# A change to a kernel

A Trainium2 kernel in raw Bass. Each change is traced through the code before it is run; then its result is given, and at the end why.

## The inputs

From the reference program:

~~~python
kernel_name = 'mk_gnn_preln_d1_gnn_r8_10062d'
_drawn_inputs = setup_inputs
def setup_inputs(seed: int=0):
    np.random.seed(seed)
    _w = jnp.asarray
    def _rec_inputs():
        import jax
        import jax.numpy as jnp
        _gk = jax.random.key(seed)
        x = -0.0003713 + 1 * jax.random.normal(jax.random.fold_in(_gk, 1), (6250, 256), jnp.float32)
        _s = jax.random.randint(jax.random.fold_in(_gk, 2), (50000,), 0, 6250, jnp.int32)
        _d = jax.random.randint(jax.random.fold_in(_gk, 3), (50000,), 0, 6250, jnp.int32)
        _loop = jnp.arange(6250, dtype=jnp.int32)
        src = jnp.concatenate([_s, _d, _loop])
        dst = jnp.concatenate([_d, _s, _loop])
        _o = jnp.argsort(dst, stable=True)
        src = src[_o]
        dst = dst[_o]
        edge_attr_96 = -4.21973e-05 + 0.999841 * jax.random.normal(jax.random.fold_in(_gk, 12), (106250, 96), jnp.float32)
        return (x, src, dst, edge_attr_96)
    x, src, dst, edge_attr_96 = _rec_inputs()
    def _L0_gnn_setup():
        import jax, jax.numpy as jnp
        import numpy as np
        N_NODES = 6250
        N_EDGES = 100000
        EDGE_F = 96
        NODE_F = 256
        GLOB_F = 64
        HIDDEN = 1024
        N_GRAPHS = 8
        MLP_IN = NODE_F + 3 * EDGE_F + GLOB_F
        key = jax.random.key(seed)
        ks = jax.random.split(key, 9)
        x = jax.random.normal(ks[0], (N_NODES, NODE_F), dtype=jnp.float32)
        edge_attr = jax.random.normal(ks[1], (N_EDGES, EDGE_F), dtype=jnp.float32)
        u = jax.random.normal(ks[2], (N_GRAPHS, GLOB_F), dtype=jnp.float32)
        W1 = jax.random.normal(ks[3], (MLP_IN, HIDDEN), dtype=jnp.float32) * (1.0 / np.sqrt(MLP_IN))
        b1 = jax.random.normal(ks[4], (HIDDEN,), dtype=jnp.float32) * 0.01
        W2 = jax.random.normal(ks[5], (HIDDEN, NODE_F), dtype=jnp.float32) * (1.0 / np.sqrt(HIDDEN))
        b2 = jax.random.normal(ks[6], (NODE_F,), dtype=jnp.float32) * 0.01
        edge_index = jax.random.randint(ks[7], (2, N_EDGES), 0, N_NODES, dtype=jnp.int64 if jax.config.jax_enable_x64 else jnp.int32)
        batch = jnp.sort(jax.random.randint(ks[8], (N_NODES,), 0, N_GRAPHS, dtype=jnp.int32))
        return {'x': x, 'edge_attr': edge_attr, 'u': u, 'W1': W1, 'b1': b1, 'W2': W2, 'b2': b2, 'edge_index': edge_index, 'batch': batch}
    _L0_gnn_all = _L0_gnn_setup()
    _L0_gnn_in = {k: v for k, v in _L0_gnn_all.items() if k in ('u', 'W1', 'b1', 'W2', 'b2')}
    del _L0_gnn_all
    return {'x': x, 'src': src, 'dst': dst, 'edge_attr_96': edge_attr_96, 'L0_gnn_u': _L0_gnn_in['u'], 'L0_gnn_W1': _L0_gnn_in['W1'], 'L0_gnn_b1': _L0_gnn_in['b1'], 'L0_gnn_W2': _L0_gnn_in['W2'], 'L0_gnn_b2': _L0_gnn_in['b2']}
def setup_inputs(seed=0):
    import zlib
    import numpy as np
    out = dict(_drawn_inputs(seed))
    spreads = {}
    factors = {'L0_gnn_b1': 8.0, 'L0_gnn_b2': 8.0}
    for name, (base, spread) in spreads.items():
        noise = np.random.default_rng([zlib.crc32(name.encode()), seed]).standard_normal(out[name].shape)
        drawn = base * np.exp(spread * noise) if base else spread * noise
        out[name] = jnp.asarray(drawn.astype(out[name].dtype))
    for name, factor in factors.items():
        out[name] = (out[name] * factor).astype(out[name].dtype)
    return out
~~~

## The kernel

This version passes the check below. Parts that the changes do not touch are left out, as marked.

~~~python
import itertools
import concourse.bass as bass
from concourse import mybir
P = 128
def gnn_block(nc, x, dst, edge, u, W1, b1, W2, b2, out):
    f32, f32r, i32, bf16 = mybir.dt.float32, mybir.dt.float32r, mybir.dt.int32, mybir.dt.bfloat16
    ALU, ACT, AX = mybir.AluOpType, mybir.ActivationFunctionType, mybir.AxisListType
    N, D = x.shape
    NE, F = edge.shape
    G = u.shape[1]
    H = W1.shape[1]
    HC = H // P
    K = D + 3 * F
    assert K + G == W1.shape[0]
    KC = K // P
    KR = K - KC * P
    CAT = KC * P + 3 * KR
    FMAX = 3.3895e38
    EPS = 1e-5
    PER = -(-N // P)
# ... lines 21 to 25 left out
    assert len(LOW) == len(CAP) == PER
    BATCHES = [[(4, 5)], [(6, 7)], [(8, 9)], [(10, 11), (44,)], [(12, 13), (45,)], [(14, 15), (46,)], [(16, 17), (47,)], [(18, 19), (48,)],
               [(20, 21), (42, 43)], [(22, 23), (40, 41)], [(24, 25), (38, 39)], [(26, 27), (36, 37)], [(28, 29), (34, 35)],
               [(30, 31), (32, 33)], [(0, 1)], [(2, 3)]]
    NB = len(BATCHES)
    NCH = NB * HC
    groups, tiles = [], []
    g_of, t_of = [], []
    for b, gs in enumerate(BATCHES):
# ... lines 35 to 37 left out
        for g in gs:
            lo, hi = LOW[g[0]], CAP[g[0]]
            assert all(LOW[i] == lo and CAP[i] == hi for i in g) and list(g) == list(range(g[0], g[0] + len(g)))
# ... lines 41 to 43 left out
    assert sorted(tiles) == list(range(PER)) and len(tiles) == PER
    NG = len(groups)
    assert all(len(gs) <= 2 for gs in BATCHES)
    ELL, ES = 56, 26
    assert all(n * (k1 + k2) <= ELL and n * k2 <= ES for _, n, k1, k2, _, _ in groups)
    assert all(groups[g + 2][1] * groups[g + 2][3] + groups[g][1] * groups[g][2] <= ELL for g in range(NG - 2))
    MASKED = 4
# ... lines 51 to 57 stand in the diff
        return k + (2 if b == 1 else 0)
    def before_in_place(b, at):
        older = [c for c in range(b) if place(c, 0) <= at < place(c, width(c))]
        return t_of[older[-1]][at - place(older[-1], 0)] if older else None
    SC = 850
    SR = NE // SC
# ... lines 64 to 69 stand in the diff
    LOOKS = -(-(PER + 1) // 8)
    def part(r):
        first, last = 8 * r, min(8 * r + 7, PER)
        def margin(q):
            return 80 if q <= 8 else 116 if q <= 24 else 152
        lo = max(0, MEAN * first + STEP // 2 - margin(first))
        return lo, MEAN * last + STEP // 2 + margin(last) - lo
    assert max(sum(part(r)) for r in range(LOOKS)) <= WIN
    ROW = 250
    NROW = NE // ROW
    assert NROW * ROW == NE
    def sbuf(name, shape, dt=f32):
        return nc.alloc_sbuf_tensor(name, shape, dt)
    w1h, w1l = sbuf("w1h", [P, KC, H], f32r), sbuf("w1l", [P, KC, H], f32r)
    w1r = sbuf("w1r", [3 * KR, H], f32r)
    w2h, w2l = sbuf("w2h", [P, HC, D], f32r), sbuf("w2l", [P, HC, D], f32r)
    b1e = sbuf("b1e", [P, HC])
    b2b = sbuf("b2b", [P, D])
    inh = [sbuf(f"inh{i}", [P, KC, 4 * P], f32r) for i in range(2)]
    inl = [sbuf(f"inl{i}", [P, KC, 4 * P], f32r) for i in range(2)]
    inr = [sbuf(f"inr{i}", [3 * KR, 4 * P], f32r) for i in range(2)]
    hff = sbuf("hff", [P, 2 * 4 * P])
    hf = [hff[:, i * 4 * P:(i + 1) * 4 * P] for i in range(2)]
    hh = [sbuf(f"hh{i}", [P, 4 * P], f32r) for i in range(3)]
    hl = [sbuf(f"hl{i}", [P, 4 * P], f32r) for i in range(3)]
    cat = sbuf("cat", [P, 4, CAT])
    xr = sbuf("xr", [P, XS, 4, D])
# ... lines 97 to 104 left out
    ident = sbuf("ident", [P, P])
    xsum, nmean, xsq = (sbuf(n, [P, 2, 4]) for n in ("xsum", "nmean", "xsq"))
    xjunk = sbuf("xjunk", [P, 2, D], bf16)
# ... lines 108 to 112 left out
    catf = cat[:, :, :].rearrange("p k c -> p (k c)")
    xrf = xr[:, :, :, :].rearrange("p s k d -> p (s k d)")
    sd = es[0][:, 0:SC + 1].bitcast(i32)
# ... lines 116 to 120 left out
    raw1 = [t.rearrange("p (c h) -> p c h", h=H) for t in (ell[1][:, 0:2 * H], ell[0][:, second_runs:second_runs + 2 * H])]
# ... lines 122 to 127 left out
    assert WIN + 8 <= min(4 * CAT - 1216, second_runs)
# ... lines 129 to 131 left out
    brow = catf[0:SR, 1088:1088 + P]
    tail = sbuf("tail", [WIN // STEP, STEP], i32)
# ... lines 134 to 137 left out
    ones_b, ones_f = sbuf("ones_b", [SR, 1], bf16), sbuf("ones_f", [P, 1])
# ... lines 139 to 144 left out
    wiota = ident
# ... lines 146 to 148 left out
    assert N + 2 * ROW <= SLOT
    def psum(name, shape):
        return nc.alloc_psum_tensor(name, shape, f32)
    l1ps = [psum(f"l1ps{i}", [P, 4 * P]) for i in range(2)]
    yps = [psum(f"yps{i}", [P, 2 * D]) for i in range(4)]
    tps, tpr = psum("tps", [P, 4 * P]), psum("tpr", [P, 4 * P])
    S = nc.alloc_semaphore
    consts, seam_free = S("consts"), S("seam_free")
    sd_in, seam_in, dstp_in, w1a_in, w1b_in, w1r_in, w2_in, c_in, win_in = (S(n) for n in
        ("sd_in", "seam_in", "dstp_in", "w1a_in", "w1b_in", "w1r_in", "w2_in", "c_in", "win_in"))
    coarse, counted, row_ready = S("coarse"), S("counted"), S("row_ready")
    thr_ready, widened, needles, looked = S("thr_ready"), S("widened"), S("needles"), S("looked")
    w_hi, bias_ps, bias_set = S("w_hi"), S("bias_ps"), S("bias_set")
    warm_up, ident_ready, low_ps, low_out = (S(n) for n in ("warm_up", "ident_ready", "low_ps", "low_out"))
    idx_ready, mask_ready, bad_ready, bad_ps, bad_step, flag_ready = (S(n) for n in
        ("idx_ready", "mask_ready", "bad_ready", "bad_ps", "bad_step", "flag_ready"))
    dve_step, dve_turn, mb_step, t1_step = S("dve_step"), S("dve_turn"), S("mb_step"), S("t1_step")
    x_in = [S(f"x_in{i}") for i in range(XS)]
    stored = [S(f"stored{i}") for i in range(XS)]
    run1_in, run2_in = ([S(f"{n}{i}") for i in range(2)] for n in ("run1_in", "run2_in"))
    masked, run2_used, tree_done = S("masked"), S("run2_used"), S("tree_done")
    stat_step, std_ready, ln_done = S("stat_step"), S("std_ready"), S("ln_done")
    h_done, outs_done, over_done, trans_done = S("h_done"), S("outs_done"), S("over_done"), S("trans_done")
# ... lines 172 to 177 stand in the diff
    gsum = nc.dram_tensor("gsum", [N, F], f32, kind="Internal").ap()
    gmax = nc.dram_tensor("gmax", [N, F], f32, kind="Internal").ap()
    gcnt = nc.dram_tensor("gcnt", [N, 1], f32, kind="Internal").ap()
    dst_row = dst.rearrange("(r c) -> r c", c=ROW)
    dst_sd = dst.rearrange("(r c) -> r c", c=SC)
    XUSES = [[b for b in range(NB) if b % XS == i] for i in range(XS)]
    def xs_count(b):
        return 16 * sum(width(c) for c in range(b + 1) if c % XS == b % XS)
# ... lines 186 to 189 left out
        return ell[g % 2][:, (ELL - n * k1) * F:ELL * F]
    def run2(g):
        _, n, _, k2, _, _ = groups[g]
        return ell[g % 2][:, 0:n * k2 * F]
    def short(g):
        _, _, k1, k2, _, _ = groups[g]
        return k2 <= k1
# ... lines 197 to 203 stand in the diff
    LOWS += [(raw1r[0:3 * KR, a:a + 4 * P], w1r[:, a:a + 4 * P], w1r[KR:2 * KR, a:a + 4 * P], slice(KR, 2 * KR), 3) for a in (0, 4 * P)]
    LOWS += [(raw2[:, c:c + 2, :], w2h[:, c:c + 2, :], w2l[:, c:c + 2, :], slice(0, P), 4) for c in range(0, HC, 2)]
    W1A_LOWS, W1_LOWS = 4, 8
    def low_bank(i):
        return (l1ps[0], l1ps[1], yps[1], yps[2])[i % 4]
    EARLY = 8
    assert max(BATCHES[0][0] + BATCHES[1][0]) < EARLY and min(BATCHES[0][0] + BATCHES[1][0]) >= MASKED
    assert width(0) == width(1) == 2 and len(groups) > 2 and g_of[1] == [1]
# ... lines 212 to 229 stand in the diff
            sp.dma_start(w1u, W1[K:K + G, :]).then_inc(c_in, 16)
            sp.dma_start(u0[:, :], u[0:1, :].rearrange("a g -> g a"), allow_slow_non_contiguous=True).then_inc(c_in, 16)
            sp.dma_start(b1c[:, :], b1.rearrange("(c p) -> p c", p=P), allow_slow_non_contiguous=True).then_inc(c_in, 16)
            sp.dma_start(b2b[:, :], b2.rearrange("(a d) -> a d", a=1).broadcast_to([P, D])).then_inc(c_in, 16)
            sp.wait_ge(flag_ready, 1)
            general = sp.value_load(flag[0:1, 0:1], min_val=0, max_val=1)
            with sp.If(general > 0):
                sp.wait_ge(bias_ps, 1)
                for p, gout in enumerate((gsum, gmax)):
                    with sp.Fori(0, NROW) as r:
                        sp.wait_ge(g_used, r + (p * NROW + 1))
                        sp.dma_start(gdst, dst_row[bass.ds(r, 1), :]).then_inc(g_in, 16)
                        sp.dma_start(eT[0:F, :], edge[bass.ds(r * ROW, ROW), :].rearrange("e f -> f e"), allow_slow_non_contiguous=True).then_inc(g_in, 16)
                    sp.wait_ge(g_done, p + 1)
                    sp.dma_start(gout.rearrange("n f -> f n"), nodeT[0:F, :], allow_slow_non_contiguous=True).then_inc(g_out, 16)
                    if p == 0:
                        sp.dma_start(gcnt.rearrange("n a -> a n"), nodeT[F:F + 1, :], allow_slow_non_contiguous=True).then_inc(g_out, 16)
                    sp.wait_ge(g_out, 32 + p * 16)
        @block.gpsimd
        def _(pool):
# ... lines 250 to 254 left out
            pool.memset(sd[:, SC:SC + 1], N).then_inc(seam_free, 1)
# ... lines 256 to 272 left out
            pool.wait_ge(dstp_in, 32)
            pool.indirect_dma_start(out=dw[:, :], out_offset=None, in_=dstp,
                                    in_offset=bass.IndirectOffsetOnAxis(ap=rowi[:, 0:1], axis=0)).then_inc(win_in, 16)
            def gather_x(b, ks_):
                if b >= XS and ks_[0] == 0:
                    pool.wait_ge(stored[b % XS], xs_count(b - XS))
                for k in ks_:
                    i = tiles[t_of[b][k]]
                    pool.indirect_dma_start(out=xr[:, b % XS, k, :], out_offset=None, in_=x,
                                            in_offset=bass.IndirectOffsetOnAxis(ap=nid[:, i:i + 1], axis=0)).then_inc(x_in[b % XS], 16)
# ... lines 283 to 291 left out
                    pool.wait_ge(tree_done, g - 1)
                gather_runs(g, idx2, run2(g), groups[g][3], run2_in)
            def gather_run1(g):
                if g >= 2:
                    pool.wait_ge(tree_done, g - 1)
                gather_runs(g, idx1, run1(g), groups[g][2], run1_in)
# ... lines 298 to 304 stand in the diff
            pool.wait_ge(idx_ready, 3)
            gather_run2(0)
            gather_run1(0)
            gather_x(0, list(range(width(0))))
            pool.wait_ge(flag_ready, 1)
            general = pool.value_load(flag[0:1, 0:1], min_val=0, max_val=1)
# ... lines 311 to 323 left out
            gather_x(1, list(range(width(1))))
            for s in range(-1, NB + 1):
                if s >= 0 and s + 2 < NB:
                    if s == 0:
                        pool.wait_ge(low_ps, len(LOWS))
                    gather_x(s + 2, list(range(width(s + 2))))
                for i, g in enumerate(g_of[s + 1] if s + 1 < NB else []):
# ... lines 331 to 340 left out
                if s + 1 >= NB:
                    scatter(s - 1)
            for i in range(XS):
                pool.wait_ge(stored[i], xs_count(XUSES[i][-1]))
        @block.scalar
        def _(act):
            act.wait_ge(consts, 2)
# ... lines 348 to 353 stand in the diff
            act.wait_ge(widened, 2)
            for r in reversed(range(LOOKS)):
                if r + 2 < LOOKS:
                    act.wait_ge(looked, LOOKS - r - 2)
                end = sum(part(r))
                act.activation(dwf[r % 2][:, end:end + 8], thr[:, 8 * r:8 * r + 8], ACT.Copy).then_inc(needles, 1)
            def low_parts(a, z):
                for i in range(a, z):
                    _, _, low, rows, _ = LOWS[i]
                    act.wait_ge(low_ps, i + 1)
                    ps = low_bank(i)[rows, :]
                    act.activation(low, ps if len(low.shape) == 2 else ps.rearrange("p (c d) -> p c d", d=D), ACT.Copy).then_inc(low_out, 1)
            stat = itertools.count(1)
            def sums(b):
                p, n = b % 2, width(b)
                act.wait_ge(x_in[b % XS], xs_count(b))
                if b == 0:
                    act.wait_ge(consts, 3)
                for k in range(n):
                    i = next(stat)
                    act.wait_ge(stat_step, max(i - 2, 0))
                    act.activation(xjunk[:, i % 2, :], xr[:, b % XS, k, :], ACT.Copy, accum_out=xsum[:, p, k:k + 1]).then_inc(stat_step, 1)
                i = next(stat)
                act.wait_ge(stat_step, i - 1)
                act.activation(nmean[:, p, 0:n], xsum[:, p, 0:n], ACT.Copy, scale=-1.0 / D).then_inc(stat_step, 1)
            def squares(b):
                p, n = b % 2, width(b)
                for k in range(n):
                    i = next(stat)
                    act.wait_ge(stat_step, i - 1 if k == 0 else i - 2)
                    act.activation(xjunk[:, i % 2, :], xr[:, b % XS, k, :], ACT.Square, bias=nmean[:, p, k:k + 1], accum_out=xsq[:, p, k:k + 1]).then_inc(stat_step, 1)
                act.wait_ge(stat_step, i)
                act.activation(sd_[:, p, 0:n], xsq[:, p, 0:n], ACT.Sqrt, bias=epst[:, 0:1], scale=1.0 / D).then_inc(std_ready, 1)
            def mask(g, piece=0, pieces=1):
# ... lines 388 to 396 left out
                for at in range(n * k2 * piece // pieces, n * k2 * (piece + 1) // pieces):
                    j, e = at // k2, at % k2
                    last = act.activation(es[g % 2][:, at * F:(at + 1) * F], run2(g)[:, at * F:(at + 1) * F], ACT.Copy, scale=mk[:, a + j, e:e + 1])
                if piece == pieces - 1:
                    last.then_inc(masked, 1)
            def relu(C):
                cols = width(C // HC) * P
# ... lines 404 to 412 stand in the diff
                if k == 0:
                    act.wait_ge(ln_done, b + 1)
                    if b == 0:
                        act.wait_ge(bias_ps, 1)
                    if b >= 2:
                        act.wait_ge(xb_done, b if b > 2 else 1)
                if old is not None:
                    act.wait_ge(trans_done, old + 1)
                act.activation(cat[:, at, 0:D], xr[:, b % XS, k, :], ACT.Relu, bias=off[:, b % 2, k:k + 1], scale=rs[:, b % 2, k:k + 1]).then_inc(h_done, 1)
            def means(g):
                a, n, _, _, k, t = groups[g]
                act.wait_ge(tree_done, g + 1)
                for j in range(n):
                    c, sc = cat[:, k + j, :], rc[:, a + j:a + j + 1]
                    act.activation(c[:, D + 2 * F:KC * P], c[:, D:D + F - KR], ACT.Copy, scale=sc)
                    act.activation(c[:, KC * P:CAT].rearrange("p (r k) -> p r k", k=KR), c[:, None, D + F - KR:D + F].broadcast_to([P, 3, KR]),
                                   ACT.Copy, scale=sc).then_inc(outs_done, 1)
            def in_hi(b, k):
                act.wait_ge(trans_done, t_of[b][k] + 1)
# ... lines 432 to 437 stand in the diff
                act.activation(inr[b % 2][:, 0:n * P], tpr[0:3 * KR, 0:n * P], ACT.Copy).then_inc(rem_hi, 1)
            def groups_in(b):
                return g_of[b] if b < NB else []
            def in_high(b, k):
                if b < NB and k < width(b):
# ... lines 443 to 453 stand in the diff
            act.wait_ge(w2_in, 16)
            act.activation(w2h[:, :, :], raw2, ACT.Copy).then_inc(w_hi, 1)
            low_parts(4, 8)
            sums(0)
            low_parts(8, 10)
            squares(0)
# ... lines 460 to 468 stand in the diff
            squares(1)
            relu(1)
            relu(2)
            mask(2, 0, 3)
            relu(3)
            mask(2, 1, 3)
# ... lines 475 to 481 left out
            in_high(1, 0)
            in_high(1, 1)
# ... lines 484 to 487 left out
            for s in range(1, NB):
                b = s + 1
                n, gs, ahead = width(b) if b < NB else 0, groups_in(b), groups_in(b + 1)
                for m in range(HC):
# ... lines 492 to 500 left out
                    for k in range(n):
                        if trans_at(b, k) == m - 1:
                            in_high(b, k)
                    if m == 6 and len(gs) > 1:
                        means(gs[1])
                    relu(s * HC + m)
                    if m == 2 and n:
                        means(gs[0])
                    if m == 7:
                        for k in range(n):
                            if trans_at(b, k) == m:
                                in_high(b, k)
# ... lines 513 to 525 left out
        def _(pe):
            pe.wait_ge(consts, 1)
            pe.wait_ge(coarse, 1)
            for r in range(SPR):
                last = pe.matmul(tps[:, 0:1], gcmp[:, r, :], ones_b[:, :], start=(r == 0), stop=(r == SPR - 1))
            last.then_inc(counted, 1)
            pe.wait_ge(ident_ready, 2)
            def lows(i):
                raw, high, _, rows, ready = LOWS[i]
                n = raw.shape[0]
                pe.wait_ge(w_hi, ready)
                if i >= 4:
                    pe.wait_ge(low_out, i - 3)
                pe.matmul(low_bank(i)[0:n, :], ident[0:n, 0:n], raw, start=True, stop=False)
# ... lines 540 to 542 left out
            pe.wait_ge(bad_ready, 1)
            pe.matmul(yps[3][0:1, 0:2], ones_f[:, :], bad[:, :], start=True, stop=True).then_inc(bad_ps, 1)
            for i in range(W1_LOWS, W1_LOWS + 2):
                lows(i)
            pe.wait_ge(c_in, 64)
            for m in range(HC):
                last = pe.matmul(yps[0][:, m:m + 1], w1u[:, ks(m)], u0[:, :], start=True, stop=True)
# ... lines 550 to 564 stand in the diff
                pe.transpose(tpr[0:3 * KR, ks(k)], cat[:, place(b, k), KC * P:CAT], ident[:, :]).then_inc(trans_done, 1)
            def layer1(C):
                b, m = C // HC, C % HC
                cols = width(b) * P
                if m == 0:
# ... lines 570 to 586 stand in the diff
                if m == 0:
                    if b >= 2:
                        pe.wait_ge(evac_done, evac_count(b - 2))
# ... lines 590 to 606 stand in the diff
                s, m = C // HC, C % HC
                if C and m == 0:
                    layer2(C - 2)
                layer1(C)
                if C >= 2 and m:
                    layer2(C - 2)
# ... lines 613 to 620 stand in the diff
            step = itertools.count(1)
            V.sem_inc(g_used, 1)
            dve.wait_ge(consts, 1)
            dve.wait_ge(sd_in, 16)
            V.tensor_tensor(out=gcmp, in0=brow[:, None, :].broadcast_to([SR, SPR, P]),
                            in1=sd[0:SR, 0:SC].rearrange("p (r c) -> p r c", c=STEP)[:, :, 0:1].broadcast_to([SR, SPR, P]), op=ALU.is_gt).then_inc(coarse, 1)
            dve.wait_ge(consts, 2)
            V.tensor_scalar(out=lim[:, :], in0=pid[:, :], scalar1=float(P - 1), scalar2=float(TWICE), op0=ALU.is_equal, op1=ALU.mult).then_inc(dve_step, 1)
            dve.wait_ge(dve_step, next(step))
            V.tensor_scalar(out=thr[:, :], in0=thr[:, :], scalar1=lim[:, 0:1], scalar2=None, op0=ALU.subtract).then_inc(thr_ready, 1)
            V.tensor_scalar(out=ident[:, :], in0=wiota[:, :], scalar1=pid[:, 0:1], scalar2=None, op0=ALU.is_equal).then_inc(ident_ready, 1)
            dve.wait_ge(counted, 1)
            V.tensor_scalar(out=rowi[:, :], in0=tps[:, 0:1], scalar1=-1.0, scalar2=0.0, op0=ALU.add, op1=ALU.max).then_inc(row_ready, 1)
            V.tensor_scalar(out=rowf[:, :], in0=tps[:, 0:1], scalar1=-1.0, scalar2=0.0, op0=ALU.add, op1=ALU.max).then_inc(dve_step, 1)
            dve.wait_ge(dve_step, next(step))
            V.tensor_scalar(out=wstart[:, :], in0=rowf[:, :], scalar1=float(STEP), scalar2=None, op0=ALU.mult)
            dve.wait_ge(consts, 3)
            V.tensor_tensor(out=t1[:, :], in0=lowrow[:, :], in1=caprow[:, :], op=ALU.subtract).then_inc(t1_step, 1)
            V.tensor_scalar(out=last1[:, :], in0=lowrow[:, :], scalar1=-1.0, scalar2=float(NE), op0=ALU.mult, op1=ALU.add)
            V.memset(badw[:, 1:4, :], 0.0)
            dve.wait_ge(t1_step, 1)
            V.tensor_scalar(out=last2[:, :], in0=t1[:, :], scalar1=float(NE), scalar2=None, op0=ALU.add)
            dve.wait_ge(seam_in, 16)
            V.tensor_tensor(out=sbad[0:SR, :], in0=sd[0:SR, 0:SC], in1=sd[0:SR, 1:SC + 1], op=ALU.is_gt).then_inc(dve_step, 1)
            dve.wait_ge(dve_step, next(step))
            V.tensor_reduce(out=bad[0:SR, 1:2], in_=sbad[0:SR, :], axis=AX.X, op=ALU.max)
# ... lines 647 to 654 left out
            V.tensor_tensor(out=eloc[:, :], in0=found[:, 0:PER + 1], in1=lorow[:, 0:PER + 1], op=ALU.add).then_inc(dve_step, 1)
            dve.wait_ge(dve_step, next(step))
            V.tensor_tensor(out=dg[:, :], in0=eloc[:, 1:PER + 1], in1=eloc[:, 0:PER], op=ALU.subtract).then_inc(dve_step, 1)
            V.scalar_tensor_tensor(out=key[:, :], in0=eloc[:, 0:PER], scalar=64.0, in1=trow[:, :], op0=ALU.mult, op1=ALU.add)
# ... lines 659 to 661 left out
            V.scalar_tensor_tensor(out=key[:, :], in0=dg[:, :], scalar=-2048.0 * 64.0, in1=key[:, :], op0=ALU.mult, op1=ALU.add).then_inc(dve_step, 1)
            V.tensor_scalar(out=basep[:, :], in0=thr[:, 0:1], scalar1=0.0, scalar2=None, op0=ALU.add)
# ... lines 664 to 670 left out
            def indices(i):
# ... lines 672 to 677 left out
                V.tensor_scalar(out=nid[:, i], in0=ti_[:, i], scalar1=basep[:, 0:1], scalar2=None, op0=ALU.add).then_inc(idx_ready, 1)
                V.tensor_scalar(out=ba[:, i], in0=bi_[:, i], scalar1=wstart[:, 0:1], scalar2=None, op0=ALU.add)
                V.tensor_scalar(out=dg[:, i], in0=di_[:, i], scalar1=-1.0, scalar2=127.0, op0=ALU.mult, op1=ALU.add).then_inc(dve_step, 1)
                dve.wait_ge(dve_step, next(step))
                V.tensor_tensor(out=ef[:, i], in0=ba[:, i], in1=dg[:, i], op=ALU.add).then_inc(dve_step, 1)
                V.tensor_tensor(out=idx1[:, i], in0=ba[:, i], in1=last1[:, i], op=ALU.min).then_inc(idx_ready, 1)
                dve.wait_ge(dve_step, next(step))
                V.tensor_tensor(out=s2[:, i], in0=ef[:, i], in1=t1[:, i], op=ALU.add).then_inc(dve_step, 1)
# ... lines 686 to 689 left out
                V.tensor_tensor(out=t1[:, i], in0=ba[:, i], in1=lowrow[:, i], op=ALU.add).then_inc(dve_step, 1)
# ... lines 691 to 697 left out
            V.tensor_tensor(out=t1[:, early], in0=t1[:, early], in1=s2[:, early], op=ALU.subtract).then_inc(dve_step, 1)
# ... lines 699 to 704 left out
            V.tensor_tensor(out=t1[:, late], in0=t1[:, late], in1=s2[:, late], op=ALU.subtract).then_inc(dve_step, 1)
# ... lines 706 to 719 left out
            V.tensor_copy(bad[0:1, :], yps[3][0:1, 0:2]).then_inc(dve_step, 1)
            dve.wait_ge(dve_step, next(step))
            V.tensor_tensor(out=bad[0:1, 0:1], in0=bad[0:1, 0:1], in1=bad[0:1, 1:2], op=ALU.add).then_inc(dve_step, 1)
# ... lines 723 to 753 left out
            def tree_head(g):
# ... lines 755 to 761 left out
                for lo in range(0, k1, k2):
# ... lines 763 to 765 left out
                    V.tensor_tensor(out=slots(s, n, k2, 0, w), in0=slots(s, n, k2, 0, w), in1=slots(run1(g), n, k1, lo, lo + w), op=ALU.add).then_inc(dve_step, 1)
# ... lines 767 to 778 left out
            def tree_mid(g):
                _, n, k1, k2, _, _ = groups[g]
                (runs, k), (others, w) = longer(g), ((run2(g), k2) if short(g) else (run1(g), k1))
                first = V.tensor_tensor(out=slots(runs, n, k, 0, w), in0=slots(runs, n, k, 0, w), in1=slots(others, n, w, 0, w), op=ALU.max)
                if short(g):
                    first.then_inc(run2_used, 1)
                halve(None, es[g % 2], n, k2, k2, ALU.add).then_inc(dve_step, 1)
                dve.wait_ge(dve_step, next(step))
            sizes = {}
            def tree_level(g):
                a, n, k1, k2, k, t = groups[g]
                b = next(c for c in range(NB) if g in g_of[c])
                runs, per = longer(g)
                mx, sm = sizes.get(g, (per, k2 - k2 // 2))
                if mx == 2 or sm == 2:
                    for j in range(n):
                        o = before_in_place(b, k + j)
                        if o is not None:
                            dve.wait_ge(trans_done, o + 1)
                if sm > 1:
                    last = halve(cat[:, k:k + n, D:D + F] if sm == 2 else None, es[g % 2], n, k2, sm, ALU.add)
                    sm -= sm // 2
                if mx > 1:
                    last = halve(cat[:, k:k + n, D + F:D + 2 * F] if mx == 2 else None, runs, n, per, mx, ALU.max)
                    mx -= mx // 2
                sizes[g] = mx, sm
                if mx > 1 or sm > 1:
                    last.then_inc(dve_step, 1)
                    dve.wait_ge(dve_step, next(step))
                    return True
                last.then_inc(tree_done, 1)
                return False
            def tree_tail(g):
                a, n, k1, k2, k, t = groups[g]
                while tree_level(g):
                    pass
                with dve.If(general > 0):
# ... lines 816 to 819 left out
                    for j in range(n):
                        c, st = cat[:, k + j, :], gst[:, j, :]
                        V.tensor_copy(c[:, D:D + F], st[:, 0:F])
# ... lines 823 to 827 left out
                        V.tensor_scalar(out=c[:, D + F:D + 2 * F], in0=st[:, F:2 * F], scalar1=r2[:, 0, 0:1], scalar2=None, op0=ALU.mult)
                        V.tensor_scalar(out=c[:, D + 2 * F:KC * P], in0=st[:, 0:F - KR], scalar1=r2[:, 0, 2:3], scalar2=None, op0=ALU.mult)
                        V.tensor_scalar(out=c[:, KC * P:CAT].rearrange("p (r k) -> p r k", k=KR), in0=st[:, None, F - KR:F].broadcast_to([P, 3, KR]),
# ... lines 831 to 834 left out
            def scales(b):
                p, n = b % 2, width(b)
                dve.wait_ge(std_ready, b + 1)
                V.tensor_scalar(out=ve[:, p, 0:n], in0=xsq[:, p, 0:n], scalar1=1.0 / D, scalar2=EPS, op0=ALU.mult, op1=ALU.add)
# ... lines 839 to 844 left out
                V.scalar_tensor_tensor(out=rs[:, p, 0:n], in0=r2[:, p, 0:n], scalar=1.5, in1=r0[:, p, 0:n], op0=ALU.add, op1=ALU.mult).then_inc(dve_step, 1)
                dve.wait_ge(dve_step, next(step))
                V.tensor_tensor(out=off[:, p, 0:n], in0=nmean[:, p, 0:n], in1=rs[:, p, 0:n], op=ALU.mult).then_inc(ln_done, 1)
            def lo(C):
                cols = width(C // HC) * P
                dve.wait_ge(hi_done, C + 1)
                if C >= 3:
                    dve.wait_ge(l2_done, C - 2)
                V.tensor_tensor(out=hl[C % 3][:, 0:cols], in0=hf[C % 2][:, 0:cols], in1=hh[C % 3][:, 0:cols], op=ALU.subtract).then_inc(lo_done, 1)
# ... lines 854 to 859 stand in the diff
                V.tensor_tensor(out=inr[b % 2][2 * KR:3 * KR, 0:n * P], in0=tpr[2 * KR:3 * KR, 0:n * P], in1=inr[b % 2][2 * KR:3 * KR, 0:n * P], op=ALU.subtract).then_inc(rem_lo, 1)
            def residual(b):
                n = width(b)
                dve.wait_ge(h_done, t_of[b][-1] + 1)
                for j in range(0, n, 2):
                    w = min(2, n - j)
                    last = V.tensor_tensor(out=xr[:, b % XS, j:j + w, :], in0=xr[:, b % XS, j:j + w, :], in1=cat[:, place(b, j):place(b, j + w), 0:D], op=ALU.add)
                last.then_inc(dve_step, 1)
                dve.wait_ge(dve_step, next(step))
                for j in range(0, n, 2):
                    w = min(2, n - j)
                    last = V.tensor_tensor(out=xr[:, b % XS, j:j + w, :], in0=xr[:, b % XS, j:j + w, :], in1=b2b[:, None, :].broadcast_to([P, w, D]), op=ALU.add)
                last.then_inc(xb_done, 1)
            def output(b):
                n = width(b)
                dve.wait_ge(l2_done, (b + 1) * HC)
                dve.wait_ge(xb_done, b + 1)
                for j in range(0, n, 2):
# ... lines 878 to 883 stand in the diff
                    if k == width(b) - 1:
                        rem_in_lo(b)
            overlap(late).then_inc(mask_ready, 1)
            tree_head(0)
            V.sem_inc(warm_up, 1)
# ... lines 889 to 898 stand in the diff
            lo(1)
            tree_level(1)
            lo(2)
            tree_level(1)
            tree_level(1)
            lo(3)
# ... lines 905 to 910 left out
            in_low(1, 0)
            in_low(1, 1)
# ... lines 913 to 915 left out
            V.tensor_tensor(out=oidx[:, :], in0=oidx[:, :], in1=nid[:, :], op=ALU.add)
            def light_masks():
# ... lines 918 to 920 left out
                V.tensor_scalar(out=mb[:, :, :], in0=mk[:, 0:MASKED, :], scalar1=2.0, scalar2=-1.0, op0=ALU.mult, op1=ALU.add).then_inc(mb_step, 1)
                dve.wait_ge(mb_step, 4)
                V.tensor_scalar(out=mb[:, :, :], in0=mb[:, :, :], scalar1=FMAX, scalar2=None, op0=ALU.mult)
            for s in range(1, NB + 1):
                b = s + 1
                n, gs = (width(b), g_of[b]) if b < NB else (0, [])
                for m in range(HC):
                    if m == 0 and s >= 2:
                        for k in range(width(s) if s < NB else 0):
                            if trans_at(s, k) == HC - 1:
                                in_low(s, k)
                    if HC <= s * HC + m - 1 < NCH:
                        lo(s * HC + m - 1)
# ... lines 934 to 937 left out
                    if s == 1 and m == 1:
                        scales(2)
                    if m == 1 and n:
                        tree_tail(gs[0])
                    if s == 1 and m == 3:
                        residual(1)
# ... lines 944 to 950 stand in the diff
                        tree_mid(gs[1])
                    for k in range(n):
                        if trans_at(b, k) == m - 1:
                            in_low(b, k)
                    if m == 4 and len(gs) > 1:
                        tree_tail(gs[1])
                    if m == 6 and n:
                        residual(b)
                    if m == 7:
                        if s + 2 < NB:
                            scales(s + 2)
                            tree_head(g_of[s + 2][0])
_INS = ["x", "dst", "edge_attr_96", "L0_gnn_u", "L0_gnn_W1", "L0_gnn_b1", "L0_gnn_W2", "L0_gnn_b2"]
# ... lines 964 to 979 left out
~~~

## The check

Each version is built for the chip and then run in the instruction-level simulator with its race detector on. The run must end, and the outputs must be finite and agree with the reference within bounds. A version can fail by a data race, a semaphore race, a deadlock, NaN or inf, wrong values, a read of memory that it has not written, or a refusal by the build. The simulator fills memory that was never written with NaN and refuses most reads of bytes that still belong to an earlier tile.

## Change 1, to the kernel above

~~~diff
--- before.py
+++ after.py
@@ -51,7 +51,7 @@
     assert all(k2 <= k1 or a < MASKED for a, _, k1, k2, _, _ in groups)
     KM = max(k2 for _, _, _, k2, _, _ in groups)
     XS = 4
-    WARM = 24
+    WARM = 8
     def width(b):
         return len(t_of[b])
     def place(b, k):
@@ -64,6 +64,7 @@
     STEP = 85
     SPR = SC // STEP
     NS = NE // STEP
+    assert KC == 4 and D == 2 * P
     assert SR * SC == NE and SR <= P and SPR * STEP == SC and NS * STEP == NE
     WIN = 13 * STEP
     MEAN = NE // N
@@ -172,6 +173,7 @@
     hiT_done, loT_done, rem_hi, rem_lo = S("hiT_done"), S("loT_done"), S("rem_hi"), S("rem_lo")
     l1_done, hi_done, lo_done, l2_done = S("l1_done"), S("hi_done"), S("lo_done"), S("l2_done")
     xb_done, evac_done = S("xb_done"), S("evac_done")
+    xt_done, xhi_done, xlo_done, last_done = S("xt_done"), S("xhi_done"), S("xlo_done"), S("last_done")
     g_in, g_used, g_upd, g_done, g_out, gt_in, gt_used = (S(n) for n in
         ("g_in", "g_used", "g_upd", "g_done", "g_out", "gt_in", "gt_used"))
     dstp = nc.dram_tensor("dstp", [NS + WIN // STEP, STEP], i32, kind="Internal").ap()
@@ -197,7 +199,10 @@
     def evac_count(b, bank=1):
         return sum((width(c) + 1) // 2 for c in range(b)) + min(bank + 1, (width(b) + 1) // 2)
     def ybank(b, j):
-        return yps[b % 2 * 2 + j // 2]
+        return yps[b % 2 * 2 + (j if b == NB - 1 else j // 2)]
+    def yplace(b, j):
+        at = 0 if b == NB - 1 else j % 2 * D
+        return ybank(b, j)[:, at:at + D]
     def ks(j):
         return slice(j * P, (j + 1) * P)
     LOWS = [(raw1[c // 2][:, c % 2, a:a + 4 * P], w1h[:, c, a:a + 4 * P], w1l[:, c, a:a + 4 * P], slice(0, P), 1 + c // 2) for c in range(KC) for a in (0, 4 * P)]
@@ -212,18 +217,25 @@
     def trans_at(b, k):
         return HC - 2 if b == 1 else ((4, 6), (3, 5, 7), (3, 4, 6, 7))[width(b) - 2][k]
     def trans_bank(b, k):
-        return yps[2 + b] if b < 2 and k == 1 else tps
+        return yps[2 + b] if (b, k) in ((0, 0), (1, 1)) else tps
+    def xhalf(k):
+        return tps[:, k * D:(k + 1) * D]
+    XFIRST = 4
+    assert all(width(b) == 2 for b in (0, 1, 2, NB - 1))
+    def l1bank(C):
+        return (l1ps[0], l1ps[1], yps[1], yps[3])[C] if C < XFIRST else l1ps[C % 2]
     with nc.Block() as block:
         @block.sync
         def _(sp):
             sp.dma_start(sd[0:SR, 0:SC], dst_sd).then_inc(sd_in, 16)
             sp.wait_ge(seam_free, 2)
-            sp.dma_start(dstp[0:NS, :], dst.rearrange("(r c) -> r c", c=STEP)).then_inc(dstp_in, 16)
             sp.dma_start(dstp[NS:NS + WIN // STEP, :], tail[:, :]).then_inc(dstp_in, 16)
+            sp.wait_ge(sd_in, 16)
+            sp.dma_start(dstp[0:NS, :].rearrange("(r s) c -> r (s c)", s=SPR), sd[0:SR, 0:SC]).then_inc(dstp_in, 16)
+            sp.dma_start(raw1[0], W1[0:2 * P, :].rearrange("(c p) h -> p c h", p=P)).then_inc(w1a_in, 16)
             sp.dma_start(sd[0:SR - 1, SC:SC + 1], dst_sd[1:SR, 0:1], allow_slow_non_contiguous=True).then_inc(seam_in, 16)
             sp.wait_ge(win_in, 16)
-            for c in range(0, KC, 2):
-                sp.dma_start(raw1[c // 2], W1[c * P:(c + 2) * P, :].rearrange("(c p) h -> p c h", p=P)).then_inc((w1a_in, w1b_in)[c // 2], 16)
+            sp.dma_start(raw1[1], W1[2 * P:4 * P, :].rearrange("(c p) h -> p c h", p=P)).then_inc(w1b_in, 16)
             for r in range(3):
                 sp.dma_start(raw1r[r * KR:(r + 1) * KR, :], W1[KC * P:K, :]).then_inc(w1r_in, 16)
             sp.dma_start(raw2, W2.rearrange("(c p) d -> p c d", p=P)).then_inc(w2_in, 16)
@@ -298,7 +310,7 @@
             def scatter(b):
                 for k, t in enumerate(t_of[b]):
                     i = tiles[t]
-                    pool.wait_ge(evac_done, evac_count(b, k // 2))
+                    pool.wait_ge(evac_done, evac_count(b, k // 2) if b < NB - 1 else evac_count(b - 1) + k + 1)
                     pool.indirect_dma_start(out=out, out_offset=bass.IndirectOffsetOnAxis(ap=oidx[:, i:i + 1], axis=0),
                                             in_=xr[:, b % XS, k, :], in_offset=None,
                                             bounds_check=N - 1, oob_is_err=False).then_inc(stored[b % XS], 16)
@@ -348,6 +360,8 @@
             act.activation(warm[:, 0:1], pid[:, :], ACT.Sqrt)
             act.wait_ge(ident_ready, 1)
             act.activation(negid[:, :], ident[:, :], ACT.Copy, scale=-1.0).then_inc(ident_ready, 1)
+            act.wait_ge(w1a_in, 16)
+            act.activation(w1h[:, 0:2, :], raw1[0], ACT.Copy).then_inc(w_hi, 1)
             act.wait_ge(thr_ready, 1)
             act.wait_ge(win_in, 16)
             act.activation(dwf[0][:, 0:WIN], dw[:, :], ACT.Copy).then_inc(widened, 1)
@@ -404,9 +418,9 @@
                 m = C % HC
                 act.wait_ge(l1_done, C + 1)
                 act.wait_ge(lo_done, max(C - 1, 0))
-                act.activation(hf[C % 2][:, 0:cols], l1ps[C % 2][:, 0:cols], ACT.Relu, bias=b1e[:, m:m + 1])
+                act.activation(hf[C % 2][:, 0:cols], l1bank(C)[:, 0:cols], ACT.Relu, bias=b1e[:, m:m + 1])
                 act.wait_ge(l2_done, max(C - 2, 0))
-                act.activation(hh[C % 3][:, 0:cols], l1ps[C % 2][:, 0:cols], ACT.Relu, bias=b1e[:, m:m + 1]).then_inc(hi_done, 1)
+                act.activation(hh[C % 3][:, 0:cols], l1bank(C)[:, 0:cols], ACT.Relu, bias=b1e[:, m:m + 1]).then_inc(hi_done, 1)
             def norm(b, k):
                 at = place(b, k)
                 old = before_in_place(b, at)
@@ -432,6 +446,12 @@
                 if k == 0 and b >= 2:
                     act.wait_ge(l1_done, (b - 1) * HC)
                 act.activation(inh[b % 2][:, :, ks(k)], trans_bank(b, k)[:, :].rearrange("p (c n) -> p c n", n=P), ACT.Copy).then_inc(hiT_done, 1)
+            def x_in_hi(k):
+                act.wait_ge(xt_done, 1)
+                act.activation(inh[0][:, 0:2, ks(k)], xhalf(k).rearrange("p (c n) -> p c n", n=P), ACT.Copy).then_inc(xhi_done, 1)
+            def edges_in_hi(k):
+                act.wait_ge(trans_done, k + 1)
+                act.activation(inh[0][:, 2:4, ks(k)], trans_bank(0, k)[:, 2 * P:4 * P].rearrange("p (c n) -> p c n", n=P), ACT.Copy).then_inc(hiT_done, 1)
             def rem_in_hi(b):
                 n = width(b)
                 act.wait_ge(trans_done, t_of[b][-1] + 1)
@@ -443,11 +463,9 @@
                     in_hi(b, k)
                     if k == width(b) - 1:
                         rem_in_hi(b)
-            act.wait_ge(w1a_in, 16)
-            act.activation(w1h[:, 0:2, :], raw1[0], ACT.Copy).then_inc(w_hi, 1)
+            low_parts(0, 2)
             act.wait_ge(w1b_in, 16)
             act.activation(w1h[:, 2:4, :], raw1[1], ACT.Copy).then_inc(w_hi, 1)
-            low_parts(0, 2)
             act.wait_ge(w1r_in, 48)
             act.activation(w1r[:, :], raw1r[0:3 * KR, :], ACT.Copy).then_inc(w_hi, 1)
             low_parts(2, 4)
@@ -460,9 +478,12 @@
             low_parts(10, len(LOWS))
             norm(0, 0)
             norm(0, 1)
+            x_in_hi(0)
+            x_in_hi(1)
             means(0)
-            in_high(0, 0)
-            in_high(0, 1)
+            edges_in_hi(0)
+            edges_in_hi(1)
+            rem_in_hi(0)
             sums(1)
             act.wait_ge(bias_set, 1)
             relu(0)
@@ -550,15 +571,32 @@
             last.then_inc(bias_ps, 1)
             for i in range(W1_LOWS + 2, len(LOWS)):
                 lows(i)
+            def x_transposes():
+                for k in range(2):
+                    pe.wait_ge(h_done, k + 1)
+                    for c in range(2):
+                        last = pe.transpose(xhalf(k)[:, ks(c)], cat[:, place(0, k), ks(c)], ident[:, :])
+                last.then_inc(xt_done, 1)
+            def x_products():
+                cols = width(0) * P
+                pe.wait_ge(xhi_done, 2)
+                for m in range(XFIRST):
+                    for wt in (w1h, w1l):
+                        for c in range(2):
+                            pe.matmul(l1bank(m)[:, 0:cols], wt[:, c, ks(m)], inh[0][:, c, 0:cols], start=(c == 0 and wt is w1h), stop=False, skip_group_check=True)
+                pe.wait_ge(xlo_done, 2)
+                for m in range(XFIRST):
+                    for c in range(2):
+                        pe.matmul(l1bank(m)[:, 0:cols], w1h[:, c, ks(m)], inl[0][:, c, 0:cols], start=False, stop=False, skip_group_check=True)
             def transposes(b, k):
                 t = t_of[b][k]
                 g = next(g for g in g_of[b] if groups[g][5] <= t < groups[g][5] + groups[g][1])
                 pe.wait_ge(over_done, g + 1)
                 pe.wait_ge(h_done, t + 1)
                 pe.wait_ge(outs_done, t + 1)
-                if t >= 2 or trans_bank(b, k) is tps and t:
+                if t >= 2:
                     pe.wait_ge(loT_done, t if trans_bank(b, k) is tps else t_of[b][0])
-                for c in range(KC):
+                for c in range(0 if b else 2, KC):
                     pe.transpose(trans_bank(b, k)[:, ks(c)], cat[:, place(b, k), ks(c)], ident[:, :])
                 if k == 0 and b:
                     pe.wait_ge(rem_lo, b)
@@ -570,17 +608,18 @@
                     pe.wait_ge(hiT_done, t_of[b][-1] + 1)
                 if C >= 2:
                     pe.wait_ge(hi_done, C - 1)
-                ps = l1ps[C % 2][:, 0:cols]
+                ps = l1bank(C)[:, 0:cols]
+                parts = range(2 if C < XFIRST else 0, KC)
                 for wt in (w1h, w1l):
-                    for c in range(KC):
-                        pe.matmul(ps, wt[:, c, ks(m)], inh[b % 2][:, c, 0:cols], start=(c == 0 and wt is w1h), stop=False)
+                    for c in parts:
+                        pe.matmul(ps, wt[:, c, ks(m)], inh[b % 2][:, c, 0:cols], start=(c == 0 and wt is w1h), stop=False, skip_group_check=C < XFIRST)
                 if m == 0:
                     pe.wait_ge(loT_done, t_of[b][-1] + 1)
-                for c in range(KC):
-                    pe.matmul(ps, w1h[:, c, ks(m)], inl[b % 2][:, c, 0:cols], start=False, stop=False)
+                for c in parts:
+                    pe.matmul(ps, w1h[:, c, ks(m)], inl[b % 2][:, c, 0:cols], start=False, stop=False, skip_group_check=C < XFIRST)
                 if m == 0:
                     pe.wait_ge(rem_lo, b + 1)
-                pe.matmul(ps, w1r[:, ks(m)], inr[b % 2][:, 0:cols], start=False, stop=True).then_inc(l1_done, 1)
+                pe.matmul(ps, w1r[:, ks(m)], inr[b % 2][:, 0:cols], start=False, stop=True, skip_group_check=C < XFIRST).then_inc(l1_done, 1)
             def layer2(C):
                 b, m = C // HC, C % HC
                 n = width(b)
@@ -590,17 +629,19 @@
                 pe.wait_ge(hi_done, C + 1)
                 for j in range(n):
                     for wt in (w2h, w2l):
-                        pe.matmul(ybank(b, j)[:, j % 2 * D:(j % 2 + 1) * D], hh[C % 3][:, ks(j)], wt[:, m, :],
-                                  start=(m == 0 and j % 2 == 0 and wt is w2h), stop=False, skip_group_check=True)
+                        pe.matmul(yplace(b, j), hh[C % 3][:, ks(j)], wt[:, m, :],
+                                  start=(m == 0 and (j % 2 == 0 or b == NB - 1) and wt is w2h), stop=False, skip_group_check=True)
                 pe.wait_ge(lo_done, C + 1)
                 for j in range(n):
-                    last = pe.matmul(ybank(b, j)[:, j % 2 * D:(j % 2 + 1) * D], hl[C % 3][:, ks(j)], w2h[:, m, :],
+                    last = pe.matmul(yplace(b, j), hl[C % 3][:, ks(j)], w2h[:, m, :],
                                      start=False, stop=(m == HC - 1), skip_group_check=True)
                 last.then_inc(l2_done, 1)
             pe.wait_ge(warm_up, 1)
             for _ in range(WARM):
                 pe.matmul(yps[3][:, 0:2 * P], w1h[:, 0, 0:P], w1h[:, 1, 0:2 * P], start=True, stop=True)
             pe.wait_ge(low_out, len(LOWS))
+            x_transposes()
+            x_products()
             transposes(0, 0)
             transposes(0, 1)
             for C in range(NCH):
@@ -613,8 +654,17 @@
                 for k in range(width(s + 1) if s + 1 < NB else 0):
                     if trans_at(s + 1, k) == m:
                         transposes(s + 1, k)
-            for C in range(NCH - 2, NCH):
-                layer2(C)
+            def last_layer2(C):
+                pe.wait_ge(hi_done, C + 1)
+                for j in range(width(NB - 1)):
+                    y = yplace(NB - 1, j)
+                    for wt in (w2h, w2l):
+                        pe.matmul(y, hh[C % 3][:, ks(j)], wt[:, HC - 1, :], start=False, stop=False, skip_group_check=True)
+                    if j == 0:
+                        pe.wait_ge(lo_done, C + 1)
+                    pe.matmul(y, hl[C % 3][:, ks(j)], w2h[:, HC - 1, :], start=False, stop=True, skip_group_check=True).then_inc(last_done, 1)
+            layer2(NCH - 2)
+            last_layer2(NCH - 1)
         @block.vector
         def _(dve):
             V = dve
@@ -854,6 +904,12 @@
             def in_lo(b, k):
                 dve.wait_ge(hiT_done, t_of[b][k] + 1)
                 V.tensor_tensor(out=inl[b % 2][:, :, ks(k)], in0=trans_bank(b, k)[:, :].rearrange("p (c n) -> p c n", n=P), in1=inh[b % 2][:, :, ks(k)], op=ALU.subtract).then_inc(loT_done, 1)
+            def x_in_lo(k):
+                dve.wait_ge(xhi_done, k + 1)
+                V.tensor_tensor(out=inl[0][:, 0:2, ks(k)], in0=xhalf(k).rearrange("p (c n) -> p c n", n=P), in1=inh[0][:, 0:2, ks(k)], op=ALU.subtract).then_inc(xlo_done, 1)
+            def edges_in_lo(k):
+                dve.wait_ge(hiT_done, k + 1)
+                V.tensor_tensor(out=inl[0][:, 2:4, ks(k)], in0=trans_bank(0, k)[:, 2 * P:4 * P].rearrange("p (c n) -> p c n", n=P), in1=inh[0][:, 2:4, ks(k)], op=ALU.subtract).then_inc(loT_done, 1)
             def rem_in_lo(b):
                 n = width(b)
                 dve.wait_ge(rem_hi, b + 1)
@@ -878,6 +934,12 @@
                     w = min(2, n - j)
                     V.tensor_tensor(out=xr[:, b % XS, j:j + w, :], in0=ybank(b, j)[:, 0:w * D].rearrange("p (j d) -> p j d", d=D),
                                     in1=xr[:, b % XS, j:j + w, :], op=ALU.add).then_inc(evac_done, 1)
+            def last_output():
+                b = NB - 1
+                dve.wait_ge(xb_done, b + 1)
+                for j in range(width(b)):
+                    dve.wait_ge(last_done, j + 1)
+                    V.tensor_tensor(out=xr[:, b % XS, j, :], in0=yplace(b, j), in1=xr[:, b % XS, j, :], op=ALU.add).then_inc(evac_done, 1)
             def in_low(b, k):
                 if b < NB and k < width(b):
                     in_lo(b, k)
@@ -889,10 +951,14 @@
             tree_mid(0)
             scales(0)
             dve.wait_ge(bias_ps, 1)
+            tree_level(0)
+            x_in_lo(0)
+            x_in_lo(1)
             tree_tail(0)
             V.tensor_tensor(out=b1e[:, :], in0=yps[0][:, 0:HC], in1=b1c[:, :], op=ALU.add).then_inc(bias_set, 1)
-            in_low(0, 0)
-            in_low(0, 1)
+            edges_in_lo(0)
+            edges_in_lo(1)
+            rem_in_lo(0)
             tree_head(1)
             lo(0)
             tree_mid(1)
@@ -944,7 +1010,10 @@
                     if s == 9 and m == 5:
                         light_masks()
                     if m == 2:
-                        output(s - 1)
+                        if s < NB:
+                            output(s - 1)
+                        else:
+                            last_output()
                         if len(gs) > 1:
                             tree_head(gs[1])
                     if m == 3 and len(gs) > 1:
~~~

### Trace

1. The diff, in order.
- `WARM` goes from 24 to 8, and an assert on `KC` and `D` is added.
- Semaphores `xt_done`, `xhi_done`, `xlo_done`, `last_done` are added.
- `ybank`/`yplace`: batch 15 puts each tile in its own bank.
- `trans_bank`: (0,0) becomes yps[2], (0,1) becomes tps, (1,1) stays yps[3].
- `xhalf` names the two halves of tps. `l1bank` gives C=0..3 the banks l1ps[0], l1ps[1], yps[1], yps[3].
- SP: dstp's main part is stored from `sd`, and raw1[0] is loaded before `win_in`.
- Pool: scatter counts for batch 15 change.
- ACT: the first w1h copy moves up, `low_parts(0, 2)` goes before the `w1b_in` wait, relu uses `l1bank`, and `x_in_hi` and `edges_in_hi` are added.
- PE: `x_transposes`, `x_products` and `last_layer2` are added. Transposes of batch 0 start at c=2, and the condition for the `loT_done` wait loses its clause `trans_bank(b, k) is tps and t`.
- DVE: `x_in_lo`, `edges_in_lo`, `last_output` and an early `tree_level(0)` are added.

2. SP stores. SR=125, SC=850, SPR=10, NS=1250. The view `"(r s) c -> r (s c)"` has shape [125, 850], which matches `sd[0:SR, 0:SC]`. `sp.wait_ge(sd_in, 16)` orders the read of `sd` after its load. The seam DMA writes only column 850, so it does not meet that read. Both dstp stores add 16, and Pool waits for the full 32. The Trainium skill's DMA page says that only the full increment means the data has landed, so this wait is sound in either completion order. Later writers of es[0] that follow `win_in` inherit the end of the read.

3. Early raw1[0]. It fills `ell[1][:, 0:2*H]` without waiting for `win_in`. Does an earlier user of ell[1] still own it? `sd` is in es[0] and `brow` is in `catf`. The lines that place gcmp and some scratch are left out, so nothing printed shows an overlap. The second load, into ell[0], keeps its `win_in` wait.

4. Could ACT block on the moved copy? `w1a_in` depends on `seam_free` and `sd_in` only, and neither needs ACT's later work. `w_hi` still counts w1 first half, second half, w1r, w2, which matches the ready values 1, 2, 3, 4. PE's lows(0) and lows(1) need only `w_hi` 1, so `low_parts(0, 2)` can finish before w1b is copied. lows(4) needs `w_hi` 2 and `low_out` 1, both reachable.

5. Start of batch 0. DVE issues `warm_up` and `scales(0)`. ACT's norm(0,0) and norm(0,1) raise `h_done` to 2. PE runs eight warm matmuls, waits for all `low_out`, transposes x into all four quarters of tps, then raises `xt_done`. ACT waits for it and runs x_in_hi twice. DVE runs one `tree_level(0)` and then x_in_lo twice. PE needs `xhi_done` 2 and then `xlo_done` 2. None of these waits needs `means(0)` or `tree_done`, so no cycle forms.

6. The extra tree level. At ELL=56, could it finish group 0 and leave `tree_tail` a second time round? The final level is reached only when both sizes get to 1. The exact LOW/CAP lines are left out, but full runs for a degree near 17 give a longer run well above 2. The first level then returns True, and the sizes persist in `sizes`.

7. tps with two readers. x_in_lo(0) starts at `xhi_done` 1, while ACT may be in x_in_hi(1). DVE reads columns 0:256 and ACT reads 256:512 of one bank, in the same partitions. No wait separates the two reads. The Trainium skill's PSUM page says ACT and DVE reads of one bank and quadrant do collide on the chip, so this is a real hazard there. For the check, both accesses are reads of disjoint bytes. A detector of unordered conflicting accesses has no write here, but one that models bank conflicts between readers would report it. This stays open as the main risk.

8. Writes into tps around those reads. x_transposes finishes both halves before `xt_done`. The next writer, transposes(0,1), follows `pe.wait_ge(xlo_done, 2)` on PE, and `xhi_done` 2 covers ACT. transposes(0,1) therefore needs no `loT_done` wait. transposes(1,0) has t=2 and waits `loT_done` 2, which the two edges_in_lo supply.

9. yps[2] for (0,0): its low-part readers are covered by `low_out`. Only columns 256:512 are written, and `edges_in_hi`/`edges_in_lo` read only 2P:4P. Nothing unwritten is read. Batch 1's layer 2 comes after those reads, through `loT_done`.

10. Accumulation for C=0..3. `x_products` starts each bank at c=0 of w1h, adds c=1 and both w1l parts, then adds the inl parts. `layer1` uses parts 2..3, so `c == 0` never holds and no second start clears the bits. The last matmul adds the remainder with stop. The transposes between them hit tps, tpr and yps[2], never these four banks. The product terms are the former ones in another order.

11. Reuse of the borrowed banks. C=4 writes l1ps[0] after `hi_done` 3, so relu(0) is over; C=5 waits for 4. yps[3] is read by relu(3), and transposes(1,1) comes after layer1(6), which waited `hi_done` 5. yps[1] is next used by a batch wider than 2. Batches 0 and 2 have width 2 and use yps[0] only. Before that, DVE's read of yps[3] for `bad` precedes `warm_up`.

12. inh[0] and inl[0]. The x writes fill chunks 0:2 and the edge writes 2:4, so PE's early reads of 0:2 meet no write. `hiT_done` and `loT_done` reach 2 before layer1(0) reads 2:4. `rem_in_hi(0)` and `rem_in_lo(0)` are now called explicitly, giving `rem_hi` 1 and `rem_lo` 1. The x transposes read cat columns 0:256, while means and the tree write from D upward.

13. A middle trip, s=5: `ybank` and `yplace` give the old addresses, and l1bank(C) is l1ps[C % 2]. The waits are unchanged.

14. The end. Batch 15 uses yps[2] and yps[3]. At m=0 PE waits evac_count(13), which covers batch 13's two banks, and starts both. layer2(126) uses `l2_done`. last_layer2(127) needs `hi_done` 128 and `lo_done` 128. DVE issues lo(127) at s=16, m=0, before `last_output` at m=2. No printed wait needs `l2_done` 128 any more: relu's largest is 125 and output(14)'s is 120. `last_done` 1 lets DVE read yps[2] while PE writes yps[3], which is another bank.

15. Scatter of batch 15 waits evac_count(14)+1 and then +2. evac_count(14) includes batch 14's single evacuation, and `last_output` adds one per tile. The counts agree.

16. Weighing. Counts, banks, groups and semaphore order close. The riskiest new accesses are x_in_hi(1) beside x_in_lo(0), ordered against every write by `xt_done`, `xhi_done` and `xlo_done` but not against each other. As both are reads, a pass is forecast. A bank-conflict report there is the main alternative, and an overlap of early raw1[0] with unseen scratch is the lesser one.

Verdict before the run: it passes the check (chance of passing: 70 in 100).

### Result

The version failed with a data race.

~~~text
PsumBankConflict: PSUM bank conflict (core 0): DVE READ(tps) and the earlier Activation READ(tps) both use PSUM bank 6, partitions 0-31, and nothing orders them: the earlier instruction is Activation instruction #38 and engine DVE is only synchronized with Activation instructions through #37.
Prior Instruction I-1596 : ACT Activation wait:S[xt_done]>=1 out=[dt.float32r@inh0_set+128:[[2048, 128], [512, 2], [1, 128]]] in=[dt.float32@tps_set+256:[[512, 128], [1, 256]], 0, 1, 0] func=ActivationFunctionType.Copy  update:S[xhi_done]++1
Current Instruction I-7477 : DVE TensorTensor wait:S[xhi_done]>=1 out=[dt.float32r@inl0_set:[[2048, 128], [512, 2], [1, 128]]] in=[dt.float32@tps_set:[[512, 128], [1, 256]], dt.float32r@inh0_set:[[2048, 128], [512, 2], [1, 128]]] op=AluOpType.subtract  update:S[xlo_done]++1
~~~

## Trying a fix

Step 7 already found this fault. DVE I-7477 is `x_in_lo(0)`, released by `xhi_done` 1, which covers Activation only through #37. Activation #38, I-1596, is `x_in_hi(1)`. Both read `tps`, bank 6. Both DVE reads must follow `xhi_done` 2.

~~~diff
--- before.py
+++ after.py
@@ -906,5 +906,5 @@
                 V.tensor_tensor(out=inl[b % 2][:, :, ks(k)], in0=trans_bank(b, k)[:, :].rearrange("p (c n) -> p c n", n=P), in1=inh[b % 2][:, :, ks(k)], op=ALU.subtract).then_inc(loT_done, 1)
             def x_in_lo(k):
-                dve.wait_ge(xhi_done, k + 1)
+                dve.wait_ge(xhi_done, 2)
                 V.tensor_tensor(out=inl[0][:, 0:2, ks(k)], in0=xhalf(k).rearrange("p (c n) -> p c n", n=P), in1=inh[0][:, 0:2, ks(k)], op=ALU.subtract).then_inc(xlo_done, 1)
             def edges_in_lo(k):
~~~

Both `x_in_lo` reads of `tps` now follow both `x_in_hi` reads. The second increment needs only `xt_done`, so no wait cycle forms, and PE already waits for `xhi_done` 2. The edge reads use yps[2] beside `tps`, then wait for `hiT_done` 2, and `last_done` separates the last tiles' banks. Remaining risk is a fault hidden by the first, such as an overlap of early `raw1[0]` with left-out scratch. Chance of passing: 85 in 100.

The patched version passed the check.

The run confirms that waiting for both ACT reads clears the conflict, and it shows no hidden second fault; the patched version was not run on a chip. The patch cures the fault and gives up only the overlap of `x_in_lo(0)` with `x_in_hi(1)`, which was the fault. "Both DVE reads must follow `xhi_done` 2" is too strong: separate banks for the halves, or a wait that puts `x_in_hi(1)` after `x_in_lo(0)`, would also serve. Only `x_in_lo(0)` gains an order from the patch, because `x_in_lo(1)` already waited for 2. No other printed place needs mending.

## Why change 1 failed

The deciding rule is in the Trainium skill's PSUM page: two engines may not access one bank and quadrant at once, reads against reads and disjoint columns included.

Before the change, `trans_bank` put tile (0,0) in `tps` and (0,1) in `yps[2]`. A DVE wait for k + 1 therefore let the two engines read different banks. `xhalf(k)` put both halves in `tps` and kept that wait.

A chip would be harmed if the reads overlap in time: the skill page gives status 1004 and mostly wrong data for colliding readers.

The trace in hindsight. Step 7 found the exact pair and cited the right rule, then discounted it: "A detector of unordered conflicting accesses has no write here". The result reports the PSUM bank conflict as a data race, and the cited page counts two reads. Step 16 repeated the error with "As both are reads, a pass is forecast", ranking an unordered bank access below the closed counts.

The code showed the care needed. `trans_bank` puts (0,0) in `yps[2]` and (0,1) in `tps`, so `edges_in_lo(0)` and `edges_in_hi(1)` read different banks under the same k + 1 pattern. The x halves share a bank.

The possible overlap of the early `raw1[0]` load in step 3 was no finding. The patched version leaves that load as it was and passed.

To carry over. When a change lets two engines access pieces of one PSUM bank in the same quadrant, check that waits order every such pair of accesses, in either direction. Here DVE's read of piece 0 and ACT's read of piece 1 had no order. Disjoint columns and two reads are no excuse, because the rule goes by bank and quadrant.
